# A change to a kernel

A Trainium2 kernel in Tile for eight cores. Each change is traced through the code before it is run; then its result is given, and at the end why.

## The inputs

From the reference program:

~~~python
kernel_name = 'mk_seq_preln_d1_jaxref_r8_125019'
_drawn_inputs = setup_float32
def setup_float32(seed: int=0):
    np.random.seed(seed)
    _w = jnp.asarray
    def _L0_attn_setup():
        import jax, jax.numpy as jnp
        import numpy as np
        B, S, HID = (1, 256, 512)
        NH, NKV = (32, 8)
        HD = HID // NH
        GROUPS = NH // NKV
        ROPE_THETA = 10000.0
        def _rope_cos_sin(seq_len, head_dim, dtype=jnp.float32):
            inv_freq = 1.0 / ROPE_THETA ** (jnp.arange(0, head_dim, 2, dtype=jnp.float32) / head_dim)
            t = jnp.arange(seq_len, dtype=jnp.float32)
            freqs = jnp.outer(t, inv_freq)
            emb = jnp.concatenate([freqs, freqs], axis=-1)
            return (jnp.cos(emb).astype(dtype), jnp.sin(emb).astype(dtype))
        def _rotate_half(x):
            x1, x2 = jnp.split(x, 2, axis=-1)
            return jnp.concatenate([-x2, x1], axis=-1)
        def _apply_rope(x, cos, sin):
            return x * cos[None, None] + _rotate_half(x) * sin[None, None]
        key = jax.random.key(0)
        k1, k2, k3, k4, k5 = jax.random.split(key, 5)
        return {'hidden_states': jax.random.normal(k1, (B, S, HID), jnp.float32), 'Wq': jax.random.normal(k2, (NH * HD, HID), jnp.float32) * 0.02, 'Wk': jax.random.normal(k3, (NKV * HD, HID), jnp.float32) * 0.02, 'Wv': jax.random.normal(k4, (NKV * HD, HID), jnp.float32) * 0.02, 'Wo': jax.random.normal(k5, (HID, NH * HD), jnp.float32) * 0.02}
    _L0_attn_in = _L0_attn_setup()
    def _L0_ffn_setup():
        import jax, jax.numpy as jnp
        import numpy as np
        HIDDEN = 512
        INTER = 1376
        key = jax.random.key(0)
        k0, k1, k2, k3 = jax.random.split(key, 4)
        scale_h = 1.0 / np.sqrt(HIDDEN)
        scale_i = 1.0 / np.sqrt(INTER)
        return {'x': jax.random.normal(k0, (4, 32, HIDDEN), dtype=jnp.float32), 'w_gate': jax.random.normal(k1, (INTER, HIDDEN), dtype=jnp.float32) * scale_h, 'w_up': jax.random.normal(k2, (INTER, HIDDEN), dtype=jnp.float32) * scale_h, 'w_down': jax.random.normal(k3, (HIDDEN, INTER), dtype=jnp.float32) * scale_i}
    _L0_ffn_in = _L0_ffn_setup()
    _d = {'L0_attn_hidden_states': _L0_attn_in['hidden_states'], 'L0_attn_Wq': _L0_attn_in['Wq'], 'L0_attn_Wk': _L0_attn_in['Wk'], 'L0_attn_Wv': _L0_attn_in['Wv'], 'L0_attn_Wo': _L0_attn_in['Wo'], 'L0_ffn_w_gate': _L0_ffn_in['w_gate'], 'L0_ffn_w_up': _L0_ffn_in['w_up'], 'L0_ffn_w_down': _L0_ffn_in['w_down']}
    _x0 = _d['L0_attn_hidden_states']
    _d['L0_attn_hidden_states'] = jax.random.normal(jax.random.fold_in(jax.random.key(0), 1), (2, 1024, 512), dtype=_x0.dtype)
    del _x0
    return _d
def setup_float32(seed=0):
    import zlib
    import numpy as np
    out = dict(_drawn_inputs(seed))
    spreads = {}
    factors = {'L0_attn_Wq': 8.0, 'L0_attn_Wk': 8.0, 'L0_attn_Wv': 2.691, 'L0_attn_Wo': 2.788}
    for name, (base, spread) in spreads.items():
        noise = np.random.default_rng([zlib.crc32(name.encode()), seed]).standard_normal(out[name].shape)
        drawn = base * np.exp(spread * noise) if base else spread * noise
        out[name] = jnp.asarray(drawn.astype(out[name].dtype))
    for name, factor in factors.items():
        out[name] = (out[name] * factor).astype(out[name].dtype)
    return out
def setup_inputs():
    return {k: jnp.asarray(v).astype(jnp.bfloat16) for k, v in setup_float32(0).items()}
~~~

## The kernel

This version passes the check below. Parts that the changes do not touch are left out, as marked.

~~~python
from contextlib import ExitStack
import numpy as np
import ml_dtypes
from concourse import bass, mybir
from concourse.libnrt import PhysicalAddress, get_dma_mask_from_physical, logical_to_physical_core_id
F32 = mybir.dt.float32
BF = mybir.dt.bfloat16
FP = mybir.dt.float16
I32 = mybir.dt.int32
AF = mybir.ActivationFunctionType
OP = mybir.AluOpType
AX = mybir.AxisListType
NEG = -1.0e9
GUESS = 28.0
THRESH = 0.2495
GROUPS = [list(range(8))]
def input_shard_spec():
    return {"L0_attn_hidden_states": ("core_a", None, None)}
def _tables():
    inv = 1.0 / 10000.0 ** (np.arange(0, 16, 2, dtype=np.float32) / 16.0)
    t = np.arange(1024, dtype=np.float32)
    fr = np.outer(t, inv)
    cos = np.concatenate([np.cos(fr), np.cos(fr)], -1)
    sin = np.concatenate([-np.sin(fr), np.sin(fr)], -1)
    cs = np.stack([cos, sin], 1).astype(np.float16)
    kcs = np.ascontiguousarray(cs.reshape(8, 128, 2, 16).transpose(1, 2, 0, 3))
    qcs = np.ascontiguousarray(cs.reshape(2, 128, 4, 2, 16).transpose(2, 1, 3, 0, 4))
    v = np.arange(32)
    p = np.arange(128)
    L = np.zeros((4, 128, 128), np.float32)
    for i in range(4):
        m = (4 * v[:, None] + i < p[None]) & (p[None] <= 4 * v[:, None] + i + 4)
        L[i] = np.tile(np.where(m, NEG, 0.0), (4, 1))
    R = np.tile(np.where(v[:, None] >= v[None], 1.0, 0.0), (4, 1))
    tt = np.arange(128)
    kk = np.arange(512)
    M = np.stack([np.where(kk[None] <= 4 * tt[:, None] + i, 0.0, NEG) for i in range(4)])
    pos = 4 * tt[None] + np.arange(4)[:, None]
    sh = np.select([pos < 1, pos < 2, pos < 4, pos < 8, pos < 16, pos < 32], [0.0, 6.0, 11.0, 16.0, 20.0, 24.0], GUESS) / 8.0
    G = np.stack([sh, -sh], -1).astype(np.float32)
    bf = ml_dtypes.bfloat16
    return G, kcs, qcs, L.astype(bf), R.astype(bf), M.astype(bf), np.eye(128, dtype=np.float32)
def kernel(tc, ins, outs):
    nc = tc.nc
    x = ins["L0_attn_hidden_states"]
    wq, wk, wv, wo = (ins["L0_attn_W" + s] for s in "qkvo")
    wg, wu, wd = ins["L0_ffn_w_gate"], ins["L0_ffn_w_up"], ins["L0_ffn_w_down"]
    out = outs[0]
    pid = nc.partition_id()
    own = pid % 4
    G_h, kcs_h, qcs_h, L_h, R_h, M_h, eye = _tables()
    dram = lambda a, n: nc.inline_tensor(a, name=n)
    kcs_d, qcs_d = dram(kcs_h, "kcs_d"), dram(qcs_h, "qcs_d")
    G_d = dram(G_h, "G_d")
    L_d, R_d, M_d = dram(L_h, "L_d"), dram(R_h, "R_d"), dram(M_h, "M_d")
    eyef_d = dram(eye.astype(np.float16), "eyef_d")
    eyeb_d = dram(eye.astype(ml_dtypes.bfloat16), "eyeb_d")
    with ExitStack() as es:
        sb = es.enter_context(tc.sbuf_pool(name="sb", bufs=1))
        wk_ = es.enter_context(tc.sbuf_pool(name="wk", bufs=2))
        pp = es.enter_context(tc.sbuf_pool(name="pp", bufs=4))
        sps = es.enter_context(tc.psum_pool(name="sps", bufs=3))
        spo = es.enter_context(tc.psum_pool(name="spo", bufs=1))
        spm = es.enter_context(tc.psum_pool(name="spm", bufs=1))
        def wide(dt=F32):
            return sps.tile([128, 2, 512 if dt == F32 else 1024], dt, name="S", tag="S")
        def bank(shape, dt=F32, big=False):
            if big:
                return sps.tile(shape, dt, name="S", tag="S")
            return spm.tile(shape, dt, name="mp", tag="misc")
        xT = sb.tile([128, 4, 1024], BF, name="xT")
        wkvT = sb.tile([128, 4, 256], BF, name="wkvT")
        wqT = sb.tile([128, 4, 512], BF, name="wqT")
        woT = sb.tile([128, 4, 512], BF, name="woT")
# ... lines 75 to 81 stand in the diff
        Lm = sb.tile([128, 128], BF, name="Lm")
        Rm = sb.tile([128, 32], BF, name="Rm")
        Mk = sb.tile([128, 512], BF, name="Mk")
        idf = sb.tile([128, 128], FP, name="idf")
        idb = sb.tile([128, 128], BF, name="idb")
        onesb = sb.tile([128, 128], BF, name="onesb")
# ... lines 88 to 108 stand in the diff
        nc.sync.dma_start(Rm[:], R_d[:])
        nc.sync.dma_start(idb[:], eyeb_d[:])
        nc.sync.dma_start_transpose(woT[:], wo[:, :])
        nc.sync.dma_start_transpose(wgT[:], wg[:, :])
# ... lines 113 to 126 stand in the diff
        qtok = [sb.tile([128, 32, 32], FP, name=f"qtok{c}") for c in range(2)]
        qsel = [sb.tile([128, 2, 4, 32], FP, name=f"qsel{c}") for c in range(2)]
        for b in range(2):
            nc.vector.memset(qtok[b][:, :, 16:32], 0.0)
            nc.vector.memset(qsel[b][:, :, :, 16:32], 0.0)
            nc.vector.memset(ktok[b][:, :, :, 17:32], 0.0)
            nc.vector.memset(ktok[b][:, :, :, 16:17], 32.0)
            nc.vector.memset(V[b][:, :, :, 17:32], 0.0)
            nc.vector.memset(V[b][:, :, :, 16:17], 1.0)
        class Stats:
            def __init__(self, n, name):
                self.n = n
                self.st = sb.tile([128, n, 6], F32, name=name + "_st")
                self.mv = sb.tile([128, n, 2], F32, name=name + "_mv")
                self.rs = sb.tile([128, n], F32, name=name + "_rs")
            def bn(self, k, src):
                nc.vector.bn_stats(self.st[:, k, :], src)
            def rstd(self):
                for k in range(self.n):
                    nc.vector.bn_aggr(self.mv[:, k, :], self.st[:, k, :])
# ... lines 147 to 162 stand in the diff
            for c in range(4):
                nc.tensor.matmul(mp[:, 0, 0:256], onesb[:], wkvT[:, c, :], start=c == 0, stop=c == 3)
            yield
            nc.vector.tensor_tensor(wC[:], wkvT[:], mp[:, 0, 0:256].unsqueeze(1).to_broadcast([128, 4, 256]), OP.subtract)
        def kv_project(b, pv, tiles):
            for n, k in enumerate(tiles):
                kt = 4 * b + k
# ... lines 170 to 252 stand in the diff
            nc.vector.tensor_tensor(t1[:], qraw[:], qcs[:, 0, c, :].unsqueeze(1).to_broadcast([128, 32, 16]), OP.mult)
# ... lines 254 to 260 stand in the diff
            top = wk_.tile([128, 1], F32, name="top")
            sel = wk_.tile([128, 32], F32, name="sel")
            qs = wk_.tile([128, 2, 4, 64], FP, name="qs")
            nc.vector.tensor_reduce(n2[:], sq[:], AX.X, OP.add)
            nc.vector.tensor_reduce(top[:], n2[:], AX.X, OP.max)
            nc.vector.scalar_tensor_tensor(qs[:].rearrange("p h j (g d) -> p (h j g) d", d=16), n2[:].unsqueeze(2).to_broadcast([128, 32, 16]), top[:],
                                           q[:, :, 0:16], OP.is_ge, OP.mult)
            nc.vector.tensor_tensor(qs[:, :, 0:2], qs[:, :, 0:2], qs[:, :, 2:4], OP.add)
            nc.vector.tensor_tensor(qsel[c][:, :, :, 0:16], qs[:, :, 0].rearrange("p h (g d) -> p h g d", d=16),
# ... lines 270 to 288 stand in the diff
                else:
                    nc.vector.tensor_reduce(mx[:, kb:kb + 1], S[:], AX.X, OP.max)
            if c == 1:
                nc.vector.tensor_tensor(mx[:, 0:1], mx[:, 0:1], mx[:, 1:2], OP.max)
            nc.vector.tensor_scalar(mx[:, 0:1], mx[:, 0:1], -1.0 / 32.0, Gs[:, c, 0:1], OP.mult, OP.add)
            nc.vector.tensor_scalar(q[:, :, 16], sel[:], mx[:, 0:1], Gs[:, c, 1:2], OP.mult, OP.add)
            yield
            return (yield from q_transpose(c, big))
        def q_transpose(c, big):
            q = qtok[c]
            QT = wk_.tile([128, 2, 4, 128], FP, name="QT")
            tp = bank([128, 2, 4, 128], FP, big)
# ... lines 301 to 307 stand in the diff
            return QT
        fl = sb.tile([128, 2, 2, 4, 4], F32, name="fl")
        def flag():
            mn = sb.tile([128, 1], BF, name="flm")
            bad = sb.tile([1, 1], I32, name="flb")
            nc.vector.tensor_reduce(mn[:], fl[:].rearrange("p c h j g -> p (c h j g)"), AX.X, OP.min)
            mp = bank([1, 1])
            nc.tensor.matmul(mp[:], mn[:], onesb[:, 0:1], start=True, stop=True)
            nc.vector.tensor_scalar(bad[:], mp[:], THRESH, None, OP.is_lt)
            return nc.values_load(bad[0:1, 0:1], min_val=0, max_val=1)
        def true_max(c):
            q = qtok[c]
            nc.vector.memset(q[:, :, 16:17], 0.0)
            QT = run(q_transpose(c, True))
            ml = sb.tile([128, c + 1, 32], F32, name=f"ml{c}")
            for hd in range(32):
                h, j, gg = hd // 16, hd // 4 % 4, hd % 4
                r = slice(32 * gg, 32 * gg + 32)
                for kb in range(c + 1):
                    S = bank([128, 512], F32, True)
                    nc.tensor.matmul(S[:], QT[r, h, j, :], KT[kb][r, h, :], start=True, stop=True, tile_position=(32 * gg, 0), skip_group_check=True)
                    tr = wk_.tile([128, 512], BF, name="trash")
                    if kb == c:
                        nc.vector.tensor_tensor_reduce(tr[:], S[:], Mk[:], 1.0, NEG * 4, OP.add, OP.max, ml[:, kb, hd:hd + 1])
                    else:
                        nc.vector.tensor_reduce(ml[:, kb, hd:hd + 1], S[:], AX.X, OP.max)
            if c == 1:
                nc.vector.tensor_tensor(ml[:, 0, :], ml[:, 0, :], ml[:, 1, :], OP.max)
            nc.vector.tensor_scalar(q[:, :, 16], ml[:, 0, :], -1.0 / 32.0, None, OP.mult)
            return run(q_transpose(c, True))
        class Attention:
            def __init__(self, c, QT, checked=True):
                self.c, self.QT, self.checked = c, QT, checked
                self.A = wk_.tile([128, 32, 16], FP, name="A")
                self.P = {}
                self.rounds = [(h, kt) for h in range(2) for kt in range(4 * c + 4)]
            def W(self, kt):
                return 128 - max(0, 32 * (kt - 4 * self.c))
            def scores(self, h, kt):
                W, QT = self.W(kt), self.QT
                diag = kt >= 4 * self.c
                S2 = [wide() for _ in range(2)]
                for m in range(2 if diag else 1):
                    for gg in range(4):
                        r = slice(32 * gg, 32 * gg + 32)
                        Sv = S2[gg // 2][:, gg % 2, 0:4 * W].rearrange("p (j w) -> p j w", w=W)
                        if m == 0:
                            nc.tensor.matmul(Sv, KT[kt // 4][r, h, (kt % 4) * 128:(kt % 4 + 1) * 128], QT[r, h, :, 128 - W:128],
                                             start=True, stop=not diag, tile_position=(32 * gg, 0), skip_group_check=True)
                        else:
                            nc.tensor.matmul(Sv[:, :, 0:32], Lm[r, :], Rm[r, :].unsqueeze(1).to_broadcast([32, 4, 32]),
                                             start=False, stop=True, tile_position=(32 * gg, 0), skip_group_check=True)
                P = pp.tile([128, 4, 512], BF, name="P")
                self.P[h, kt] = P
                for gp in range(2):
                    nc.scalar.activation(P[:, 2 * gp:2 * gp + 2, 0:4 * W], S2[gp][:, :, 0:4 * W], AF.Exp, scale=0.25)
            def values(self, h, kt):
                W = self.W(kt)
                if kt == 0:
                    self.O = spo.tile([128, 4, 128], F32, name="O")
                P = self.P.pop((h, kt))
                last = kt == 4 * self.c + 3
                for gg in range(4):
                    nc.tensor.matmul(self.O[32 * gg:32 * gg + 32, :, 128 - W:128], V[kt // 4][:, kt % 4, 4 * h + gg, :],
                                     P[:, gg, 0:4 * W].rearrange("p (j w) -> p j w", w=W),
                                     start=kt == 0, stop=last, tile_position=(0, 32 * gg), skip_group_check=True)
                if last:
                    self.Os = wk_.tile([128, 4, 128], BF, name="Os")
                    nc.vector.tensor_copy(self.Os[:], self.O[:])
                    return self.normalise(h, self.Os, self.checked)
            def normalise(self, h, Os, checked=True):
                tp = bank([128, 4, 4, 32], BF)
                for j in range(4):
                    nc.tensor.transpose(tp[:, j, :, :], Os[:, j, :], idb[:])
                pass
                rl = wk_.tile([128, 4, 4], F32, name="rl")
                nc.vector.reciprocal(rl[:], tp[:, :, :, 16])
                if checked:
                    t = wk_.tile([128, 4, 4], F32, name="rlc")
                    nc.gpsimd.tensor_scalar(t[:], rl[:], 1.0e26, None, OP.is_le)
                    nc.gpsimd.tensor_scalar(fl[:, self.c, h], rl[:], 1.0e-30, None, OP.is_ge)
                    nc.gpsimd.tensor_tensor(fl[:, self.c, h], fl[:, self.c, h], t[:], OP.mult)
                nc.vector.tensor_tensor(self.A[:, 16 * h:16 * h + 16, :].rearrange("p (g j) d -> p j g d", j=4),
                                        tp[:, :, :, 0:16], rl[:].unsqueeze(3).to_broadcast([128, 4, 4, 16]), OP.mult)
                yield
        ys = [Stats(1, f"sy{c}") for c in range(2)]
        def rest(c, A, yo, tail):
            y = sb.tile([128, 512], F32, name=f"y{c}")
            yn = sb.tile([128, 512], FP, name=f"yn{c}")
            yield from rest_a(c, A, y, yn, tail)
            yield
            yield from rest_b(c, y, yn, yo, tail)
        def rest_a(c, A, y, yn, tail):
            AT = yield from transpose4(A[:].rearrange("p h d -> p (h d)"), FP, idf, "AT")
            mp = bank([128, 512])
            for k in range(4):
                nc.tensor.matmul(mp[:], AT[:, k, :], woT[:, k, :], start=k == 0, stop=k == 3)
            if tail:
                heat(14)
            nc.vector.tensor_tensor(y[:], mp[:], xo[:, c, :], OP.add)
            st = ys[c]
            st.bn(0, y[:])
            mv, rs = st.rstd().mv, st.rs
            nc.vector.tensor_scalar(yn[:], y[:], mv[:, 0, 0:1], rs[:, 0:1], OP.subtract, OP.mult)
            yield
        def rest_b(c, y, yn, yo, tail):
            ynT = yield from transpose4(yn, FP, idf, "ynT")
            hT = wk_.tile([128, 11, 128], BF, name="hT")
# ... lines 416 to 418 left out
            def gate_up(t0):
                n = min(step, 11 - t0)
                if tail:
                    S = wide()
                    gp, up = (S[:, i, 0:n * 128].rearrange("p (m t) -> p m t", t=128) for i in range(2))
                else:
                    S = bank([128, 4, 128])
                    gp, up = S[:, 0:n], S[:, 2:2 + n]
                for w, ps in ((wgT, gp), (wuT, up)):
                    for m in range(n):
                        s = 1248 if t0 + m == 10 else (t0 + m) * 128
                        for k in range(4):
                            nc.tensor.matmul(ps[:, m, :], w[:, k, s:s + 128], ynT[:, k, :],
                                             start=k == 0 and m == 0 and (tail or w is wgT), stop=k == 3, skip_group_check=True)
                return n, gp, up
            def act(t0, n, gp, up):
                th = wk_.tile([128, 4, 128], BF, name="th")
                nc.scalar.activation(th[:, 0:n, :], gp, AF.Tanh, scale=0.5 if tail else 1.0)
                if tail:
                    a = wk_.tile([128, 4, 128], BF, name="sgb")
                    u = wk_.tile([128, 4, 128], BF, name="sgu")
                    nc.scalar.activation(u[:, 0:n, :], up, AF.Copy, scale=0.5)
                    nc.vector.scalar_tensor_tensor(a[:, 0:n, :], th[:, 0:n, :], 1.0, gp, OP.add, OP.mult)
                    nc.vector.tensor_tensor(hT[:, t0:t0 + n, :], a[:, 0:n, :], u[:, 0:n, :], OP.mult)
                else:
                    a = wk_.tile([128, 4, 128], BF, name="sgb")
                    nc.vector.scalar_tensor_tensor(a[:, 0:n, :], th[:, 0:n, :], 1.0, gp, OP.add, OP.mult)
                    nc.vector.tensor_tensor(hT[:, t0:t0 + n, :], a[:, 0:n, :], up, OP.mult)
            if tail:
                parts = [(t0, gate_up(t0)) for t0 in range(0, 11, step)]
                for t0, p in parts:
                    act(t0, *p)
            else:
                last = None
                for t0 in range(0, 11, step):
                    n, gp, up = gate_up(t0)
                    gu = wk_.tile([128, 2, 2, 128], BF, name="gu")
                    nc.vector.tensor_scalar(gu[:, 0, 0:n], gp, 0.5, None, OP.mult)
                    nc.vector.tensor_copy(gu[:, 1, 0:n], up)
                    if last:
                        act(*last)
                    last = (t0, n, gu[:, 0, 0:n], gu[:, 1, 0:n])
                    yield
                act(*last)
                yield
                yield
            mp = bank([128, 512])
            for m in range(11):
                nc.tensor.matmul(mp[:], hT[:, m, :], wdT[:, m, :], start=m == 0, stop=m == 10)
            pass
            nc.vector.tensor_tensor(yo[c][:], mp[:], y[:], OP.add)
        yo = [sb.tile([128, 512], BF, name=f"yo{c}") for c in range(2)]
        rc = [sb.tile([128, 8, 512], BF, name=f"rc{c}") for c in range(2)]
        def send(cc, c):
            dv = out.rearrange("b (c t i) h -> c t b i h", c=2, i=4)[c]
            for arm in tc.SwitchCoreId([mybir.EngineType.Pool, mybir.EngineType.SP], n=128):
                base = arm.logical - arm.logical % 8
                me = arm.logical % 8
                phys = [logical_to_physical_core_id(base + r, 0, trn_type="TRN2") for r in range(8)]
                masks = [get_dma_mask_from_physical(phys[r], phys[0]) for r in range(8)]
                if me:
                    pa = PhysicalAddress.from_phys(phys[0])
                    cc.remote_dma(rc[c][:, me, :], yo[c][:], remote_sem=cc.sems[c], pid=pa.pnc, routing_id=pa.rid, dma_engine_mask=masks[me])
                else:
                    cc.wait_entry_barrier(synchronizes=[rc[c][:]])
                    nc.sync.dma_start(out=dv[:, 0, 0, :], in_=yo[c][:])
                    cc.wait_inc(cc.sems[c], sum(bin(masks[r]).count("1") for r in range(1, 8)), acquire=[rc[c][:]])
                    nc.sync.dma_start(out=dv[:, 0, 1:4, :], in_=rc[c][:, 1:4, :])
                    nc.sync.dma_start(out=dv[:, 1, :, :], in_=rc[c][:, 4:8, :])
        def run(g):
            while True:
                try:
                    next(g)
                except StopIteration as e:
                    return e.value
        class Filler:
            def __init__(self):
                self.q, self.out, self.urgent, self.held = [], {}, [], None
            def add(self, key, g):
                self.q.append((key, g))
            def step(self):
                if not self.q and not self.urgent:
                    return False
                if self.urgent and not self.held:
                    self.q.insert(0, (None, self.urgent.pop(0)))
                key, g = self.q[0]
                try:
                    self.held = next(g)
                except StopIteration as e:
                    self.out[key] = e.value
                    self.q.pop(0)
                    self.held = None
                return True
            def drain(self):
                while self.step():
                    pass
        ENG = {mybir.EngineType.PE, mybir.EngineType.Activation, mybir.EngineType.DVE, mybir.EngineType.Pool}
        def heat(n):
# ... lines 517 to 590 stand in the diff
            for h, kt in att.rounds:
                att.scores(h, kt)
                lag.append((h, kt))
                if len(lag) > 2:
                    g = att.values(*lag.pop(0))
                    if g is not None:
                        fill.urgent.append(g)
                for _ in range(per):
                    fill.step()
            return lag
        def finish_values(att, fill, lag):
            for p in lag:
                g = att.values(*p)
                fill.step()
# ... lines 605 to 611 stand in the diff
            QT1 = fill.out["QT1"]
        with ExitStack() as es2:
            if True:
                nc.vector.memset(rc[0][0:1, 0, 0:1], 0.0)
                cc = es2.enter_context(tc.collective(replica_groups=GROUPS, shared_outs=[rc[0][:], rc[1][:]], sems=2))
                att1 = Attention(1, QT1)
                def side0():
                    yield
                    yield
                    yield from g0
                    yield from rest(0, att0.A, yo, False)
                fill.add("r0", side0())
                lag = attend(att1, fill, 1)
                g1 = finish_values(att1, fill, lag)
                run(g1)
                fill.drain()
                y = sb.tile([128, 512], F32, name="y1")
                yn = sb.tile([128, 512], FP, name="yn1")
                bad = flag()
                tc.mark_branch_hint_location("slow", hint="LikelyTaken")
                run(rest_a(1, att1.A, y, yn, True))
                with tc.If(bad, preferred_fallthrough_block=True, label="slow"):
                    for c in range(2):
                        att = Attention(c, true_max(c), False)
                        for rd in att.rounds:
                            att.scores(*rd)
                            g = att.values(*rd)
                            if g is not None:
                                run(g)
                        if c == 0:
                            run(rest(0, att.A, yo, False))
                        else:
                            run(rest_a(1, att.A, y, yn, False))
                send(cc, 0)
                run(rest_b(1, y, yn, yo, True))
                send(cc, 1)
~~~

## The check

Each version is built for the chip and then run in the instruction-level simulator with its race detector on. The run must end, and the outputs must be finite and agree with the reference within bounds. A version can fail by a data race, a semaphore race, a deadlock, NaN or inf, wrong values, a read of memory that it has not written, or a refusal by the build. The simulator fills memory that was never written with NaN and refuses most reads of bytes that still belong to an earlier tile. Tile gives a tile its slot at its first write; tiles of one tag take their slots in the order in which the code first writes them, while other ready work may be reordered; a deadlock over slots is found when the kernel is built. The race detector takes semaphore waits and drains, with what follows from them, as order. Queue order serves between TensorE's matmuls and transposes, except in the row-tile case below; on another engine it does not order a compute instruction's write after an earlier compute instruction's read, whatever the distance. It also counts as data races, when nothing orders them, two engines on one PSUM bank and 32-partition quadrant, reads included; two matmuls from different row tiles of one tiling mode into one bank and quadrant; and two Pool instructions in which different Q7 cores both read or both write the same 16 partitions, the cores being counted from each operand's start partition. A wait on an engine's compute instruction covers its earlier compute instructions. Most reads of SBUF or PSUM bytes last written under another tensor's name are refused, padding included.

## Change 1, to the kernel above

~~~diff
--- before.py
+++ after.py
@@ -75,7 +75,6 @@
         wgT = sb.tile([128, 4, 1376], BF, name="wgT")
         wuT = sb.tile([128, 4, 1376], BF, name="wuT")
         wdT = sb.tile([128, 11, 512], BF, name="wdT")
-        xk = sb.tile([128, 8, 512], BF, name="xk")
         xo = sb.tile([128, 2, 512], BF, name="xo")
         kcs = sb.tile([128, 2, 8, 16], FP, name="kcs")
         qcs = sb.tile([128, 2, 2, 16], FP, name="qcs")
@@ -88,21 +87,18 @@
         Gs = sb.tile([128, 2, 2], F32, name="Gs")
         mhalf = sb.tile([128, 4], F32, name="mhalf")
         x0 = x[0]
-        xr = x0.rearrange("(k p) h -> p k h", p=128)
         xor = x0.rearrange("(c t four) h -> t c (four h)", c=2, four=4)[:, :, bass.ds(own * 512, 512)]
         nc.vector.memset(mhalf[:], -0.5)
         nc.vector.memset(Gs[:, 1, 0:1], GUESS / 8.0)
         nc.vector.memset(Gs[:, 1, 1:2], -GUESS / 8.0)
         hot = sb.tile([128, 512], BF, name="hot")
         junk = sb.tile([128, 4], F32, name="junk")
-        trash = sb.tile([128, 512], BF, name="trashA")
         nc.vector.memset(onesb[:], 1.0 / 512.0)
         nc.vector.memset(hot[:], 0.0)
         nc.sync.dma_start_transpose(wkvT[:, :, 0:128], wk[:, :])
         nc.sync.dma_start_transpose(wkvT[:, :, 128:256], wv[:, :])
+        nc.sync.dma_start_transpose(wqT[:], wq[:, :])
         nc.sync.dma_start_transpose(xT[:, :, 0:512], x0[0:512, :])
-        nc.sync.dma_start_transpose(wqT[:], wq[:, :])
-        nc.sync.dma_start(xk[:, 4:8, :], xr[:, 4:8, :])
         nc.sync.dma_start_transpose(xT[:, :, 512:1024], x0[512:1024, :])
         nc.sync.dma_start(Mk[:], M_d.rearrange("i t k -> t i k")[:, bass.ds(own, 1), :])
         nc.sync.dma_start(Lm[:], L_d.rearrange("i t k -> t i k")[:, bass.ds(own, 1), :])
@@ -113,14 +109,12 @@
         nc.sync.dma_start_transpose(wuT[:], wu[:, :])
         nc.sync.dma_start_transpose(wdT[:, 0:10, :], wd[:, 0:1280])
         nc.sync.dma_start_transpose(wdT[:, 10:11, :], wd[:, 1248:1376])
-        nc.scalar.dma_start(xk[:, 0:2, :], xr[:, 0:2, :])
-        nc.scalar.dma_start(xk[:, 2:4, :], xr[:, 2:4, :])
         nc.scalar.dma_start(xo[:, 0:1, :], xor[:, 0:1, :])
+        nc.scalar.dma_start(xo[:, 1:2, :], xor[:, 1:2, :])
         nc.gpsimd.dma_start(idf[:], eyef_d[:])
+        nc.gpsimd.dma_start(qcs[:], qcs_d.rearrange("i t a c d -> t i (a c d)")[:, bass.ds(own, 1), :])
         nc.gpsimd.dma_start(kcs[:], kcs_d[:])
-        nc.gpsimd.dma_start(qcs[:], qcs_d.rearrange("i t a c d -> t i (a c d)")[:, bass.ds(own, 1), :])
         nc.gpsimd.dma_start(Gs[:, 0:1, :], G_d.rearrange("i t k -> t i k")[:, bass.ds(own, 1), :])
-        nc.gpsimd.dma_start(xo[:, 1:2, :], xor[:, 1:2, :])
         KT = [sb.tile([128, 2, 512], FP, name=f"KT{b}") for b in range(2)]
         V = [sb.tile([128, 4, 8, 32], BF, name=f"V{b}") for b in range(2)]
         ktok = [sb.tile([128, 4, 8, 32], FP, name=f"ktok{b}") for b in range(2)]
@@ -147,16 +141,6 @@
                 nc.vector.tensor_scalar(self.rs[:], self.mv[:, :, 1], 1e-5, None, OP.add)
                 nc.gpsimd.tensor_tensor(self.rs[:], self.rs[:], mhalf[:, 0:self.n], OP.pow)
                 return self
-            def sums(self, k, src):
-                nc.scalar.activation(trash[:], src, AF.Identity, accum_out=self.st[:, k, 0:1])
-                nc.scalar.activation(trash[:], src, AF.Square, accum_out=self.st[:, k, 1:2])
-            def rstd_of_sums(self):
-                m = self.mv[:, :, 0]
-                nc.vector.tensor_scalar(m, self.st[:, :, 0], 1.0 / 512.0, None, OP.mult)
-                nc.vector.tensor_tensor(m, m, m, OP.mult)
-                nc.vector.tensor_scalar(self.rs[:], self.st[:, :, 1], 1.0 / 512.0, 1e-5, OP.mult, OP.add)
-                nc.vector.tensor_tensor(self.rs[:], self.rs[:], m, OP.subtract)
-                nc.gpsimd.tensor_tensor(self.rs[:], self.rs[:], mhalf[:, 0:self.n], OP.pow)
         wC = sb.tile([128, 4, 256], FP, name="wkvC")
         def weights_centred():
             mp = wide()
@@ -170,83 +154,72 @@
                 for c in range(4):
                     nc.tensor.matmul(pv[:, n, :], xT[:, c, kt * 128:(kt + 1) * 128], wC[:, c, :],
                                      start=c == 0 and n % 2 == 0, stop=c == 3, skip_group_check=True)
-        def kv_rope(b, kraw, eng=nc.gpsimd):
-            ks = slice(4 * b, 4 * b + 4)
-            t1 = sb.tile([128, 4, 8, 16], FP, name=f"kt1{b}")
-            t2 = sb.tile([128, 4, 8, 16], FP, name=f"kt2{b}")
-            eng.tensor_tensor(t1[:], kraw[:], kcs[:, 0, ks, :].unsqueeze(2).to_broadcast([128, 4, 8, 16]), OP.mult)
+        kraws = [sb.tile([128, 4, 8, 16], FP, name=f"kraw{b}") for b in range(2)]
+        kcss = [sb.tile([128, 2, 4, 16], FP, name=f"kcs{b}") for b in range(2)]
+        def kv_rope(b, eng, lo, n):
+            ks = slice(lo, lo + n)
+            kraw = kraws[b]
+            t1 = sb.tile([128, n, 8, 16], FP, name=f"kt1{b}{lo}")
+            t2 = sb.tile([128, n, 8, 16], FP, name=f"kt2{b}{lo}")
+            eng.tensor_tensor(t1[:], kraw[:, ks], kcss[b][:, 0, ks, :].unsqueeze(2).to_broadcast([128, n, 8, 16]), OP.mult)
             for d, s in ((slice(0, 8), slice(8, 16)), (slice(8, 16), slice(0, 8))):
-                eng.tensor_tensor(t2[:, :, :, d], kraw[:, :, :, s], kcs[:, 1, ks, d].unsqueeze(2).to_broadcast([128, 4, 8, 8]), OP.mult)
-            eng.tensor_tensor(ktok[b][:, :, :, 0:16], t1[:], t2[:], OP.add)
+                eng.tensor_tensor(t2[:, :, :, d], kraw[:, ks, :, s], kcss[b][:, 1, ks, d].unsqueeze(2).to_broadcast([128, n, 8, 8]), OP.mult)
+            eng.tensor_tensor(ktok[b][:, ks, :, 0:16], t1[:], t2[:], OP.add)
         def k_transpose(b, tp):
             for h in range(2):
                 for k in range(4):
                     nc.tensor.transpose(tp[:, h, k, :], ktok[b][:, k, 4 * h:4 * h + 4, :], idf[:])
-        def kv_block0(rs):
-            kraw = sb.tile([128, 4, 8, 16], FP, name="kraw0")
-            S = wide()
-            pv = S[:].rearrange("p a (b n) -> p (a b) n", n=256)
-            kv_project(0, pv, (0, 1, 2, 3))
-            yield
+        sq = [sb.tile([128, 4, 512], BF, name=f"xsq{b}") for b in range(2)]
+        krs = [sb.tile([128, 4], F32, name=f"krs{b}") for b in range(2)]
+        def square(b, c, eng):
+            src = xT[:, c, 512 * b:512 * b + 512]
+            if eng is nc.scalar:
+                nc.scalar.activation(sq[b][:, c], src, AF.Square)
+            else:
+                eng.tensor_tensor(sq[b][:, c], src, src, OP.mult)
+        def sums(b, a, st):
             for k in range(4):
-                nc.scalar.activation(kraw[:, k], pv[:, k, 0:128].rearrange("p (g d) -> p g d", d=16), AF.Identity, scale=rs[k][0].rs[:, rs[k][1]:rs[k][1] + 1])
-            kv_rope(0, kraw)
-            yield
-            tp = sps.tile([128, 2, 4, 128], FP, name="S", tag="S")
-            k_transpose(0, tp)
-            for k in range(0):
-                nc.scalar.activation(V[0][:, k, :, 0:16], pv[:, k, 128:256].rearrange("p (g d) -> p g d", d=16), AF.Identity, scale=rs[k][0].rs[:, rs[k][1]:rs[k][1] + 1])
-            yield
-            nc.scalar.copy(KT[0][:], tp[:].rearrange("p h k t -> p h (k t)"))
-            yield
+                for c in range(4):
+                    src = sq[b][:, c, k * 128:(k + 1) * 128] if a else xT[:, c, 512 * b + k * 128:512 * b + (k + 1) * 128]
+                    nc.tensor.matmul(st[:, b, a, k:k + 1], src, onesb[:, 0:1], start=b == 0 and a == 0 and k == 0 and c == 0, stop=c == 3, skip_group_check=True)
+        def krstd(b, st):
+            m, rs = sb.tile([128, 4], F32, name=f"km{b}"), krs[b]
+            nc.vector.tensor_copy(m[:], st[:, b, 0, :])
+            nc.vector.tensor_tensor(m[:], m[:], m[:], OP.mult)
+            nc.vector.scalar_tensor_tensor(rs[:], st[:, b, 1, :], 1e-5, m[:], OP.add, OP.subtract)
+            nc.gpsimd.tensor_tensor(rs[:], rs[:], mhalf[:], OP.pow)
+        def kscale(b, eng):
+            eng.tensor_tensor(kcss[b][:], kcs[:, :, 4 * b:4 * b + 4, :], krs[b][:].unsqueeze(1).unsqueeze(3).to_broadcast([128, 2, 4, 16]), OP.mult)
+        def v_out(b, pv):
             for k in range(4):
-                nc.scalar.activation(V[0][:, k, :, 0:16], pv[:, k, 128:256].rearrange("p (g d) -> p g d", d=16), AF.Identity, scale=rs[k][0].rs[:, rs[k][1]:rs[k][1] + 1])
-        def kv_block1(rs):
-            kraw = sb.tile([128, 4, 8, 16], FP, name="kraw1")
-            for a in (0, 2):
-                mp = bank([128, 2, 256])
-                kv_project(1, mp, (a, a + 1))
-                yield
-                rb = rs[:, a:a + 2].unsqueeze(2).to_broadcast([128, 2, 128])
-                nc.vector.tensor_tensor(kraw[:, a:a + 2].rearrange("p k g d -> p k (g d)"), mp[:, :, 0:128], rb, OP.mult)
-                rb = rs[:, a:a + 2].unsqueeze(2).unsqueeze(3).to_broadcast([128, 2, 8, 16])
-                nc.vector.tensor_tensor(V[1][:, a:a + 2, :, 0:16], mp[:, :, 128:256].rearrange("p k (g d) -> p k g d", d=16), rb, OP.mult)
-                yield
-            kv_rope(1, kraw, nc.vector)
-            yield
-            tp = bank([128, 2, 4, 128], FP)
-            k_transpose(1, tp)
-            yield
-            nc.vector.tensor_copy(KT[1][:], tp[:].rearrange("p h k t -> p h (k t)"))
+                nc.scalar.activation(V[b][:, k, :, 0:16], pv[:, k, 128:256].rearrange("p (g d) -> p g d", d=16), AF.Identity, scale=krs[b][:, k:k + 1])
         wq5 = wqT[:].rearrange("p k (h g j d) -> p k h j g d", h=2, g=4, j=4)
-        def transpose4(src, dt, idt, name, big=False):
-            tp = bank([128, 4, 128], dt, big)
+        def transpose4(src, dt, idt, name):
+            tp = bank([128, 4, 128], dt)
             for k in range(4):
                 nc.tensor.transpose(tp[:, k, :], src[:, k * 128:(k + 1) * 128], idt[:])
-            if big:
-                yield
             t = wk_.tile([128, 4, 128], dt, name=name)
             nc.vector.tensor_copy(t[:], tp[:])
             yield
             return t
-        def q_front(c, st):
-            mv, rs = st.mv, st.rs
-            big = c == 0
+        def q_norm(c, st):
             xn = wk_.tile([128, 512], FP, name="xn")
-            nc.vector.tensor_scalar(xn[:], xo[:, c, :], mv[:, 0, 0:1], rs[:, 0:1], OP.subtract, OP.mult)
-            yield
-            xnT = yield from transpose4(xn, FP, idf, "xnT", big)
-            mp = bank([128, 32, 16], F32, big)
+            nc.vector.tensor_scalar(xn[:], xo[:, c, :], st.mv[:, 0, 0:1], st.rs[:, 0:1], OP.subtract, OP.mult)
+            return xn
+        def q_project(c, xnT):
+            mp = bank([128, 32, 16], F32, True)
             for h in range(2):
                 for k in range(4):
                     nc.tensor.matmul(mp[:, 16 * h:16 * h + 16, :].rearrange("p (j g) d -> p j g d", g=4), xnT[:, k, :], wq5[:, k, h],
                                      start=k == 0 and h == 0, stop=k == 3, skip_group_check=True)
-            yield
+            return mp
+        def q_out(c, mp):
             qraw = wk_.tile([128, 32, 16], FP, name="qraw")
             sq = wk_.tile([128, 32, 16], F32, name="sq")
             nc.scalar.copy(qraw[:], mp[:])
             nc.scalar.activation(sq[:], mp[:], AF.Square)
-            yield
+            return qraw, sq
+        def q_rope(c, qraw):
             q = qtok[c]
             t1 = wk_.tile([128, 32, 16], FP, name="qo1")
             t2 = wk_.tile([128, 32, 16], FP, name="qo2")
@@ -254,7 +227,6 @@
             for d, s in ((slice(0, 8), slice(8, 16)), (slice(8, 16), slice(0, 8))):
                 nc.vector.tensor_tensor(t2[:, :, d], qraw[:, :, s], qcs[:, 1, c, d].unsqueeze(1).to_broadcast([128, 32, 8]), OP.mult)
             nc.vector.tensor_tensor(q[:, :, 0:16], t1[:], t2[:], OP.add)
-            return sq
         def q_back(c, sq):
             q, big = qtok[c], c == 0
             n2 = wk_.tile([128, 32], F32, name="n2")
@@ -270,19 +242,20 @@
                                     qs[:, :, 1].rearrange("p h (g d) -> p h g d", d=16), OP.add)
             nc.vector.tensor_scalar(sel[:], n2[:], top[:], None, OP.is_ge)
             yield
-            tp = bank([128, 2, 128], FP, big)
+            tp = bank([128, 2, 128], FP)
             for h in range(2):
                 nc.tensor.transpose(tp[:, h, :], qsel[c][:, h], idf[:])
             pass
             qsT = wk_.tile([128, 2, 128], FP, name="qsT")
+            yield True
             nc.vector.tensor_copy(qsT[:], tp[:])
             yield
             mx = wk_.tile([128, 2], F32, name="smx")
             for kb in range(c + 1):
-                S = bank([128, 512], F32, big)
+                S = bank([128, 512], F32)
                 for h in range(2):
                     nc.tensor.matmul(S[:], qsT[:, h, :], KT[kb][:, h, :], start=h == 0, stop=h == 1)
-                pass
+                yield True
                 if kb == c:
                     tr = wk_.tile([128, 512], BF, name="trash")
                     nc.vector.tensor_tensor_reduce(tr[:], S[:], Mk[:], 1.0, NEG * 4, OP.add, OP.max, mx[:, kb:kb + 1])
@@ -301,7 +274,7 @@
             for h in range(2):
                 for j in range(4):
                     nc.tensor.transpose(tp[:, h, j, :], q[:, 16 * h + 4 * j:16 * h + 4 * j + 4, :], idf[:])
-            pass
+            yield True
             for h in range(2):
                 nc.vector.tensor_copy(QT[:, h], tp[:, h])
             yield
@@ -517,74 +490,77 @@
             warm = spo.tile([128, 512], F32, name="O")
             for _ in range(n):
                 nc.tensor.matmul(warm[:], onesb[:], hot[:], start=True, stop=True, skip_group_check=True)
-        sx0, sx1, sk0, skb, sk1 = (Stats(n, nm) for n, nm in ((1, "sx0"), (1, "sx1"), (2, "sk0"), (2, "skb"), (4, "sk1")))
-        def side1():
-            sq1 = yield from q_front(1, sx1)
-            yield
-            yield from kv_block1(sk1.rs)
-            yield
-            return (yield from q_back(1, sq1))
-        A = {}
-        def go(key, n=1):
-            for _ in range(n):
-                try:
-                    next(A[key])
-                except StopIteration as e:
-                    A[key] = e.value
+        sx0, sx1 = Stats(1, "sx0"), Stats(1, "sx1")
+        def side1(qraw, sq):
+            q_rope(1, qraw)
+            yield
+            qb = q_back(1, sq)
+            yield next(qb)
+            tp = bank([128, 2, 4, 128], FP)
+            k_transpose(1, tp)
+            yield True
+            nc.vector.tensor_copy(KT[1][:], tp[:].rearrange("p h k t -> p h (k t)"))
+            yield
+            return (yield from qb)
         es.enter_context(tc.manual_schedule(engines=ENG))
         if True:
             heat(8)
             nc.scalar.activation(junk[:], mhalf[:], AF.Exp)
-            A["w"] = weights_centred()
-            go("w")
-            heat(5)
+            w = weights_centred()
+            next(w)
             sx0.bn(0, xo[:, 0, :])
             sx0.rstd()
-            go("w")
-            skb.sums(0, xk[:, 2, :])
-            skb.sums(1, xk[:, 3, :])
-            A["q"] = q_front(0, sx0)
-            go("q")
-            sk0.bn(0, xk[:, 0, :])
-            sk0.bn(1, xk[:, 1, :])
-            sk0.rstd()
-            go("q")
-            heat(3)
-            A["k"] = kv_block0([(sk0, 0), (sk0, 1), (skb, 0), (skb, 1)])
-            go("k")
-            go("q", 2)
-            skb.rstd_of_sums()
+            run(w)
+            xn0 = q_norm(0, sx0)
+            xnT0 = run(transpose4(xn0, FP, idf, "xnT"))
+            mp0 = q_project(0, xnT0)
             sx1.bn(0, xo[:, 1, :])
             sx1.rstd()
-            go("k")
-            go("q")
-            heat(6)
-            go("q")
-            A["q"] = q_back(0, A["q"])
-            A["b"] = side1()
-            go("q")
-            go("b")
-            go("k")
-            go("b")
-            go("k")
-            go("k")
-            heat(2)
-            go("q")
-            sk1.bn(0, xk[:, 4, :])
-            go("q")
-            go("b")
-            heat(2)
-            go("q")
-            go("b")
-            sk1.bn(1, xk[:, 5, :])
-            heat(2)
-            while hasattr(A["q"], "send"):
-                go("q")
-            go("b")
-            sk1.bn(2, xk[:, 6, :])
-            sk1.bn(3, xk[:, 7, :])
-            sk1.rstd()
-            QT0 = A["q"]
+            xn1 = q_norm(1, sx1)
+            qraw0, sq0 = q_out(0, mp0)
+            square(0, 2, nc.gpsimd)
+            square(0, 0, nc.vector)
+            square(0, 1, nc.vector)
+            square(0, 3, nc.scalar)
+            pv0 = wide()[:].rearrange("p a (b n) -> p (a b) n", n=256)
+            kv_project(0, pv0, range(4))
+            nc.scalar.copy(kraws[0][:].rearrange("p k g d -> p k (g d)"), pv0[:, :, 0:128])
+            st = spo.tile([128, 2, 2, 4], F32, name="O")
+            sums(0, 0, st)
+            xnT1 = run(transpose4(xn1, FP, idf, "xnT"))
+            sums(0, 1, st)
+            q_rope(0, qraw0)
+            krstd(0, st)
+            qb = q_back(0, sq0)
+            next(qb)
+            kscale(0, nc.gpsimd)
+            kv_rope(0, nc.gpsimd, 0, 2)
+            kv_rope(0, nc.vector, 2, 2)
+            next(qb)
+            next(qb)
+            pv1 = wide()[:].rearrange("p a (b n) -> p (a b) n", n=256)
+            kv_project(1, pv1, range(4))
+            for c in range(2):
+                square(1, c, nc.scalar)
+            v_out(0, pv0)
+            nc.scalar.copy(kraws[1][:].rearrange("p k g d -> p k (g d)"), pv1[:, :, 0:128])
+            for c in range(2, 4):
+                square(1, c, nc.scalar)
+            sums(1, 0, st)
+            tp = sps.tile([128, 2, 4, 128], FP, name="S", tag="S")
+            k_transpose(0, tp)
+            sums(1, 1, st)
+            nc.scalar.copy(KT[0][:, 0], tp[:, 0].rearrange("p k t -> p (k t)"))
+            nc.vector.tensor_copy(KT[0][:, 1], tp[:, 1].rearrange("p k t -> p (k t)"))
+            krstd(1, st)
+            next(qb)
+            kscale(1, nc.gpsimd)
+            kv_rope(1, nc.gpsimd, 0, 4)
+            mp1 = q_project(1, xnT1)
+            next(qb)
+            qraw1, sq1 = q_out(1, mp1)
+            v_out(1, pv1)
+            QT0 = run(qb)
         fill = Filler()
         def attend(att, fill, per):
             lag = []
@@ -605,7 +581,7 @@
             return g
         if True:
             att0 = Attention(0, QT0)
-            fill.add("QT1", A["b"])
+            fill.add("QT1", side1(qraw1, sq1))
             lag = attend(att0, fill, 2)
             g0 = finish_values(att0, fill, lag)
             fill.drain()
~~~

### Trace

1. Hunks in order.
 - Hunk 1 drops tile `xk` (8 KiB per partition).
 - Hunk 2 drops `xr` and `trashA`, and moves the `wqT` transpose ahead of `xT`, still on `nc.sync`.
 - Hunk 3 drops the `xk` loads, puts both `xo` halves on the scalar queue, and loads `qcs` before `kcs`.
 - Hunk 4 removes `sums` and `rstd_of_sums` from `Stats`.
 - Hunk 5 adds `kraws`, `kcss`, `sq`, `krs`, `square`, `sums`, `krstd`, `kscale` and `v_out`; it splits `q_front` into `q_norm`, `q_project`, `q_out` and `q_rope`.
 - Hunk 6 drops the `return sq`.
 - Hunks 7 and 8 put the `q_back` banks under tag `misc` and yield `True` while one is held.
 - Hunk 9 rewrites `side1` and the prologue; `st` takes the `spo` slot.
 - Hunk 10 feeds `side1(qraw1, sq1)` to the filler.

2. Removed names. `xk`, `xr` and `trash` have no user left in the printed lines; the other scratch tiles are `tr` with `name="trash"`. All DMA transposes stay on the one SP stream, so the transpose corruption that the Trainium skill describes under DMA, which needs two streams, does not arise. `xo[:, 0]` and `xo[:, 1]` are written before `bn` reads each. Closed.

3. Space. Out go 8 KiB (`xk`) and 1 KiB (`trashA`). In come 2 × 4 KiB (`xsq0`, `xsq1`), 2 × 256 B (`kcs0`, `kcs1`) and a few 16 B tiles; the small statistics tiles of `sk0`, `skb`, `sk1` go. `kraw` and the rope scratch keep their totals. Growth is nil or negligible.

4. The statistics. `xT[p, c, t]` is x[t, 128c+p]. For b=0, k=0, c=0, `sums` takes the stationary operand `xT[:, 0, 0:128]` and the moving `onesb[:, 0:1]`, so the output is [128 tokens, 1]; four values of c add up all 512 features times 1/512, which bf16 holds exactly. With b=1, k=3, c=3 the source is `xT[:, 3, 896:1024]`; with a=1 it is `sq[1][:, 3, 384:512]`. `krstd` gives (E[x²] + 1e-5) − m², then power −0.5. The value is right, and bf16 rounding of the squares averages out over 512 terms.

5. Written bits of `st`. Only (b, a, k, c) = (0, 0, 0, 0) has `start`; is every other column safe? The order is `sums(0, 0)`, `sums(0, 1)`, `sums(1, 0)`, `sums(1, 1)`, so that matmul is the first. The Trainium skill's PSUM page says such a matmul clears the whole 2 KiB bank on the quadrants written; M=128 covers all four. Each later column finds its bit clear at c=0, overwrites, and adds for c=1..3. The bits that `heat(8)` left are cleared. No other `start` enters the bank until `krstd(1)` has read it. Closed.

6. Slot of `spo` (one buffer). First writes: `warm` of `heat(8)`, `st`, then `att0.O`. The last reader of `st` is `krstd(1, st)`, before attention in program order. No heat call falls between. `krstd(0)` on DVE reads the bank that `sums(1, ...)` later writes on PE; both are accesses to one tile, and Tile orders same-bank pairs of two engines inside a tensor. Closed.

7. Tag `S` (three slots of two banks). First writes: weights (1), `mp0` (2), `pv0` (3), `pv1` (4), `tp` (5), `mp1` (6), the tile of `q_transpose(0)` (7). Tile 4 needs tile 1 free: `run(w)` has issued its subtraction. Tile 5 needs tile 2: `q_out(0, mp0)` is earlier. Tile 6 needs tile 3: the `kraws[0]` copy and `v_out(0, pv0)` are earlier. Tile 7 needs tile 4 or 5: `KT[0]` copies and `v_out(1, pv1)` are earlier. Every release precedes the first write that needs it, so the in-order engines form no cycle.

8. Tag `misc` (one slot). In the prologue: `xnT0` runs to its copy, `xnT1` likewise, then the second `next(qb)` transposes `qsel` and the third copies; the fourth writes the score bank and the fifth reduces it. Between the fourth and fifth, only `S` is allocated. In the filler, could an urgent `normalise` write `misc` while `side1` holds it? Each holding point yields `True`, and `step` inserts an urgent entry only under `not self.held`. `yield next(qb)` passes on None, with no bank live. For c=1 the kb=0 reduce comes before the kb=1 bank within one step. Closed.

9. Generator counts for c=0: yields come after `sel`, after the transposes, after the `qsT` copy, after the score matmul, after the `q[:, :, 16]` write, then inside `q_transpose`. Five `next(qb)` calls precede `run(qb)`, which returns `QT`. The fourth needs `KT[0]`, whose copies are issued just above it. For c=1, `KT[1]` is copied before `yield from qb`. `q_rope(1, qraw)` precedes `q_back(1)`.

10. Key rope. `kv_project` with a wide tile puts n=0,1 in one bank and n=2,3 in the next; `start` falls on n=0 and n=2. `kraws[b]` is unscaled; `kcss[b]` is `kcs` times the per-token `krs[b][:, k]`, shape [128, 2, 4, 16] on both sides. As cos and sin both carry the factor, the sum is scaled once. For b=0, Pool does tiles 0..1 and DVE tiles 2..3, with scratch names `kt100` and `kt102` apart and disjoint parts of `ktok[0]`. `ktok[..., 16:32]` keeps its memsets. `v_out` scales V by the same column. Centred weights remove the mean.

11. Operand legality. Pool touches `xT`, `sq`, `kcs`, `krs`, `kraws`, all in SBUF. In `krstd`, `scalar_tensor_tensor` takes one PSUM input, `st[:, b, 1, :]`, with `m` in SBUF. All tensor inputs start at partition 0, so the DVE quadrant hang does not apply. The ACT copy of `pv0[:, :, 0:128]` spans two banks, as do the `Exp` reads. `mhalf[:]` is [128, 4], matching `krs`. `Square` on ACT writes SBUF.

12. The two copies of `tp` into `KT[0]`. `tp` is 2 × 4 × 128 × 2 B = 2 KiB: one bank. ACT reads `tp[:, 0]` and DVE reads `tp[:, 1]` of the same bank and quadrants. Is this an unordered pair? The Trainium skill's PSUM page counts read against read as a collision. No data links the copies, so only Tile can order them: its bank tracker serialises any same-bank pair of two engines within one tensor, and both reads name `tp`. `manual_schedule` fixes issue order; nothing printed shows it dropping the waits. The pair is taken as ordered.

13. Working slots with two buffers: `xn`, `xnT`, `qraw` and `sq` each get exactly two tiles, and `QT` holds QT0 and QT1 with no third until `true_max`. `sq` inside `q_out` is local and does not shadow the list for `square`. No cycle.

14. Weighing. No fault stands. The riskiest access is the ACT and DVE read pair on the single bank of `tp`, closed by Tile's ordering of same-bank pairs within a tensor; next is `st` with one `start`, closed by the bank-wide clear. The forecast is a pass.

Verdict before the run: it passes the check (chance of passing: 84 in 100).

### Result

The version passed the check.

## Why change 1 passed

A near version deadlocked:

~~~text
concourse.bass_interp.DeadlockException: Deadlock detected!
Tile mp_633 (needed by I-634, InstMatmult from kernel.py::354) is waiting for a slot of tag 'misc' of pool 'spm' (bufs=1); all of that tag's slots are held by mp_605.
If the tiles on a line above must be live at the same time, raise bufs= for their tag or give some of them another tag.
Core 0, ins I-635, InstMatmult from kernel.py::354 deadlocked waiting for instruction I-634, InstMatmult from kernel.py::354 to start in instruction I-635
Core 0, ins I-636, InstMatmult from kernel.py::354 deadlocked waiting for instruction I-634, InstMatmult from kernel.py::354 to start in instruction I-636
[cut]
~~~

From that version to this one:

~~~diff
--- before.py
+++ after.py
@@ -248,5 +248,5 @@
             pass
             qsT = wk_.tile([128, 2, 128], FP, name="qsT")
-            yield
+            yield True
             nc.vector.tensor_copy(qsT[:], tp[:])
             yield
@@ -256,5 +256,5 @@
                 for h in range(2):
                     nc.tensor.matmul(S[:], qsT[:, h, :], KT[kb][:, h, :], start=h == 0, stop=h == 1)
-                yield
+                yield True
                 if kb == c:
                     tr = wk_.tile([128, 512], BF, name="trash")
@@ -275,5 +275,5 @@
                 for j in range(4):
                     nc.tensor.transpose(tp[:, h, j, :], q[:, 16 * h + 4 * j:16 * h + 4 * j + 4, :], idf[:])
-            yield
+            yield True
             for h in range(2):
                 nc.vector.tensor_copy(QT[:, h], tp[:, h])
@@ -499,5 +499,5 @@
             tp = bank([128, 2, 4, 128], FP)
             k_transpose(1, tp)
-            yield
+            yield True
             nc.vector.tensor_copy(KT[1][:], tp[:].rearrange("p h k t -> p h (k t)"))
             yield
~~~

The weakest place is tag `misc`, which has one slot, while `side1` runs interleaved with attention. `values` returns a `normalise`, which `attend` queues as urgent and whose transposes also write a `misc` tile. Counting from the code for `att0` with `per` = 2: rounds 0 to 4 give ten filler steps, and the tenth stops in `q_transpose(1)` with `tp` written and not yet copied. Round 5 pops (0, 3), so `normalise` becomes urgent just before step eleven. There `yield True` sets `self.held`, so `if self.urgent and not self.held` lets the `QT` copies go first; the next step inserts `normalise`.

In the near version that yield was plain. `normalise` went in front, its transposes needed the slot, and the releasing copies stood in DVE's issue order behind its `reciprocal`, which waits for the transposes. That fits "mp_633 ... is waiting for a slot of tag 'misc'", held by mp_605. The message names no roles, but it names line 354. Counted from the hunk header `+274`, that line is `nc.tensor.transpose(tp[:, j, :, :], Os[:, j, :], idb[:])`, so mp_633 is the tile of `normalise`. The 27 numbers from 606 to 632 are what the code traces after this `tp`, tiles counted with instructions: its eight transposes, thirteen entries for `scores(1, 1)` and six for `values(0, 3)` up to the copy into `Os`. So mp_605 is this `tp`. The deciding rule is Tile's, with `bufs=1` of `spm` from the code: one slot, and a holder must have had its last use before the next tile of its tag is written. The near version gave no program, so nothing of it reaches a chip.

The trace in hindsight. The forecast was right. Step 8 decided it: it asked whether an urgent `normalise` could take `misc` while `side1` holds it, and closed that with `not self.held`. It did not count the steps that make the collision real: ten before round 5, the tenth inside `q_transpose(1)`. Recounted, one detail of step 1 is wrong: of the three `xk` loads, hunk 3 drops the two on the scalar queue, while the `nc.sync` load of `xk[:, 4:8, :]` goes in hunk 2. Nothing rests on it. Step 12 rested partly on a guess about `manual_schedule`; the pass settles for the simulator that the ACT and DVE reads of `tp` were ordered. Step 4's guess that rounding of the squares averages out is settled for these inputs by the check of values.

To carry over. When generators sharing a one-slot PSUM tag are interleaved by a queue that can insert urgent work, check that every yield between a tile's write and its last read blocks the insertion, and count the steps to the insertion.
